# Initial credits on six cross-engine semaphores of the graph-attention kernel, with their wait values shifted to match and ScalarE's guard on the sloped buffer moved to another semaphore

A Trainium2 kernel in raw Bass, reviewed for correctness before it was run.

## The reference

~~~python
import numpy as np
import jax
import jax.numpy as jnp
def _softmax(x, axis=-1):
    return jax.nn.softmax(x, axis=axis)
def _gelu(x):
    return jax.nn.gelu(x, approximate=True)
def _silu(x):
    return jax.nn.silu(x)
def _sigmoid(x):
    return jax.nn.sigmoid(x)
def _layernorm(x, axis=-1, eps=1e-05):
    m = jnp.mean(x, axis=axis, keepdims=True)
    v = jnp.var(x, axis=axis, keepdims=True)
    return (x - m) / jnp.sqrt(v + eps)
def _scatter_add(tgt, idx, src, axis=0):
    return tgt.at[idx].add(src)
def _segment_sum(src, seg, n):
    return jax.ops.segment_sum(src, seg, n)
kernel_name = 'mk_adj_resnorm_d1_adj_r2_959adb'
def setup_inputs(seed: int=0):
    np.random.seed(seed)
    _w = jnp.asarray
    def _rec_inputs():
        import jax
        import jax.numpy as jnp
        _gk = jax.random.key(seed)
        x = -0.0002928 + 1 * jax.random.normal(jax.random.fold_in(_gk, 1), (8, 1024, 128), jnp.float32)
        _a = jax.random.bernoulli(jax.random.fold_in(_gk, 2), 0.015625, (8, 1024, 1024))
        adj = _a.astype(jnp.int32)
        return (x, adj)
    x, adj = _rec_inputs()
    def _L0_gnn_setup():
        import jax, jax.numpy as jnp
        import numpy as np
        LEAKY_SLOPE = 0.2
        NEG_INF = -9000000000000000.0
        def _edge_scores(h, a_k):
            e = jnp.einsum('bid,bjd->bij', h * a_k[:, 0], h)
            return jax.nn.leaky_relu(e, negative_slope=LEAKY_SLOPE)
        key = jax.random.key(seed)
        k1, k2, k3, k4, k5, k6 = jax.random.split(key, 6)
        B, N, D = (32, 256, 128)
        hidden = jax.random.normal(k1, (B, N, D), dtype=jnp.float32)
        adj = jax.random.randint(k2, (B, N, N), 0, 5, dtype=jnp.int32)
        a_0 = jax.random.normal(k3, (D, 1), dtype=jnp.float32)
        a_1 = jax.random.normal(k4, (D, 1), dtype=jnp.float32)
        a_2 = jax.random.normal(k5, (D, 1), dtype=jnp.float32)
        a_3 = jax.random.normal(k6, (D, 1), dtype=jnp.float32)
        return {'hidden': hidden, 'adj': adj, 'a_0': a_0, 'a_1': a_1, 'a_2': a_2, 'a_3': a_3}
    _L0_gnn_all = _L0_gnn_setup()
    _L0_gnn_in = {k: v for k, v in _L0_gnn_all.items() if k in ('a_0', 'a_1', 'a_2', 'a_3')}
    del _L0_gnn_all
    return {'x': x, 'adj': adj, 'L0_gnn_a_0': _L0_gnn_in['a_0'], 'L0_gnn_a_1': _L0_gnn_in['a_1'], 'L0_gnn_a_2': _L0_gnn_in['a_2'], 'L0_gnn_a_3': _L0_gnn_in['a_3']}
def reference(x, adj, L0_gnn_a_0, L0_gnn_a_1, L0_gnn_a_2, L0_gnn_a_3):
    import jax
    import jax.numpy as jnp
    def _L0_gnn_ref(hidden, adj, a_0, a_1, a_2, a_3):
        import jax, jax.numpy as jnp
        import numpy as np
        LEAKY_SLOPE = 0.2
        NEG_INF = -9000000000000000.0
        def _edge_scores(h, a_k):
            e = jnp.einsum('bid,bjd->bij', h * a_k[:, 0], h)
            return jax.nn.leaky_relu(e, negative_slope=LEAKY_SLOPE)
        h = hidden
        e_0 = _edge_scores(h, a_0)
        e_1 = _edge_scores(h, a_1)
        e_2 = _edge_scores(h, a_2)
        e_3 = _edge_scores(h, a_3)
        scores = jnp.where(adj == 1, e_0, NEG_INF)
        scores = jnp.where(adj == 2, e_1, scores)
        scores = jnp.where(adj == 3, e_2, scores)
        scores = jnp.where(adj == 4, e_3, scores)
        alpha = jax.nn.softmax(scores, axis=-1)
        return jnp.einsum('bij,bjd->bid', alpha, h)
    x = _layernorm(x + _L0_gnn_ref(x, adj, L0_gnn_a_0, L0_gnn_a_1, L0_gnn_a_2, L0_gnn_a_3), axis=-1)
    return x
_drawn_inputs = setup_inputs
def setup_inputs(seed=0):
    import zlib
    import numpy as np
    out = dict(_drawn_inputs(seed))
    spreads = {}
    factors = {}
    for name, (base, spread) in spreads.items():
        noise = np.random.default_rng([zlib.crc32(name.encode()), seed]).standard_normal(out[name].shape)
        drawn = base * np.exp(spread * noise) if base else spread * noise
        out[name] = jnp.asarray(drawn.astype(out[name].dtype))
    for name, factor in factors.items():
        out[name] = (out[name] * factor).astype(out[name].dtype)
    return out
~~~

## The kernel before

This version passed the check below.

~~~python
import concourse.bass as bass
from concourse import mybir
from contextlib import ExitStack
F32 = mybir.dt.float32
I32 = mybir.dt.int32
ALU = mybir.AluOpType
ACT = mybir.ActivationFunctionType
AX_X = mybir.AxisListType.X
P = 128
SLOPE = 0.2
NEG_INF = -9000000000000000.0
EPS = 1e-05
BANK = 512
KINDS = 4
def gnn_layer(nc, x, adj, a_all, out):
    B, N, D = x.shape
    T = N // P
    xd = x.rearrange("b (t p) d -> b p t d", p=P)
    adjd = adj.rearrange("b (t p) j -> b t p j", p=P)
    outd = out.rearrange("b (t p) d -> b t p d", p=P)
    ctx = ExitStack()
    with ctx:
        def sb(name, shape, dt=F32):
            return ctx.enter_context(nc.sbuf_tensor(name, shape, dt))
        def ps(name, shape, dt=F32):
            return ctx.enter_context(nc.psum_tensor(name, shape, dt))
        def sem(name):
            return ctx.enter_context(nc.semaphore(name))
        ident = sb("ident", [P, P])
        a_cols = sb("a_cols", [P, KINDS])
        g_x = sb("g_x", [P, T, D])
        g_hT = sb("g_hT", [P, N])
        g_ahT = sb("g_ahT", [P, KINDS, P])
        g_adj = sb("g_adj", [P, N], I32)
        g_is_kind = sb("g_is_kind", [P, KINDS, N], I32)
        g_sloped = sb("g_sloped", [P, N])
        g_leaky = sb("g_leaky", [P, N])
        g_scores = sb("g_scores", [P, N])
        g_probs = sb("g_probs", [P, N])
        g_probsT = sb("g_probsT", [P, T, P])
        g_small = sb("g_small", [P, 16])
        g_stats = sb("g_stats", [P, 6])
        g_y = sb("g_y", [P, D])
        g_o = sb("g_o", [P, D])
        ps_edges = ps("ps_edges", [P, N])
        ps_trans = ps("ps_trans", [P, T, P])
        ps_out = ps("ps_out", [P, BANK])
        ident_zeroed = sem("ident_zeroed")
        ident_ready = sem("ident_ready")
        a_loaded = sem("a_loaded")
        g_x_loaded = sem("g_x_loaded")
        g_adj_loaded = sem("g_adj_loaded")
        g_xT_ready = sem("g_xT_ready")
        g_hT_ready = sem("g_hT_ready")
        g_ahT_ready = sem("g_ahT_ready")
        g_dve_done = sem("g_dve_done")
        g_edges_ready = sem("g_edges_ready")
        g_sloped_ready = sem("g_sloped_ready")
        g_leaky_ready = sem("g_leaky_ready")
        g_selected = sem("g_selected")
        g_negmax_ready = sem("g_negmax_ready")
        g_probs_ready = sem("g_probs_ready")
        g_probsT_ready = sem("g_probsT_ready")
        g_probsT_copied = sem("g_probsT_copied")
        g_out_ready = sem("g_out_ready")
        g_var_ready = sem("g_var_ready")
        g_std_ready = sem("g_std_ready")
        g_o_ready = sem("g_o_ready")
        g_stored = sem("g_stored")
        block = ctx.enter_context(nc.Block())
        g_negmax = g_small[:, 0:1]
        g_sum = g_small[:, 1:2]
        g_rsum = g_small[:, 2:3]
        g_meanvar = g_small[:, 3:5]
        g_vareps = g_small[:, 5:6]
        g_std = g_small[:, 6:7]
        g_rstd = g_small[:, 7:8]
        def general_sync(sp):
            with sp.Fori(0, B) as b:
                sp.wait_ge(g_o_ready, b * T)
                sp.dma_start(g_x[:, :, :], xd[bass.ds(b, 1)].rearrange("a p t d -> (a p) t d")).then_inc(g_x_loaded, 16)
                with sp.Fori(0, T) as t:
                    sp.wait_ge(g_ahT_ready, b * T + t)
                    sp.dma_start(g_adj[:, :], adjd[bass.ds(b, 1), bass.ds(t, 1)].rearrange("a c p j -> (a c p) j")).then_inc(g_adj_loaded, 16)
                    sp.wait_ge(g_o_ready, b * T + t + 1)
                    sp.dma_start(outd[bass.ds(b, 1), bass.ds(t, 1)].rearrange("a c p d -> (a c p) d"), g_o[:, :]).then_inc(g_stored, 16)
            sp.wait_ge(g_stored, 16 * B * T)
        def general_tensor(pe):
            with pe.Fori(0, B) as b:
                pe.wait_ge(g_x_loaded, b * 16 + 16)
                pe.wait_ge(g_probsT_copied, b * T)
                for t in range(T):
                    last = pe.transpose(ps_trans[:, t, :], g_x[:, t, :], ident[:, :])
                last.then_inc(g_xT_ready, 1)
                pe.wait_ge(g_hT_ready, b + 1)
                pe.nop(nofuse=True)
                with pe.Fori(0, T) as t:
                    pe.wait_ge(g_ahT_ready, b * T + t + 1)
                    for k in range(KINDS):
                        pe.wait_ge(g_leaky_ready, (b * T + t) * KINDS + k)
                        for c in range(0, N, BANK):
                            last = pe.matmul(ps_edges[:, c:c + BANK], g_ahT[:, k, :], g_hT[:, c:c + BANK],
                                             start=True, stop=True)
                        last.then_inc(g_edges_ready, 1)
                    pe.wait_ge(g_probs_ready, b * T + t + 1)
                    for j in range(T):
                        last = pe.transpose(ps_trans[:, j, :], g_probs[:, j * P:(j + 1) * P], ident[:, :])
                    last.then_inc(g_probsT_ready, 1)
                    pe.wait_ge(g_probsT_copied, b * T + t + 1)
                    for j in range(T):
                        last = pe.matmul(ps_out[:, 0:D], g_probsT[:, j, :], g_x[:, j, :],
                                         start=(j == 0), stop=(j == T - 1))
                    last.then_inc(g_out_ready, 1)
        def general_scalar(act):
            with act.Fori(0, B * T) as g:
                for k in range(KINDS):
                    act.wait_ge(g_edges_ready, g * KINDS + k + 1)
                    act.wait_ge(g_selected, g * KINDS + k)
                    act.activation(g_sloped[:, :], ps_edges[:, :], ACT.Copy, scale=SLOPE).then_inc(g_sloped_ready, 1)
                act.wait_ge(g_negmax_ready, g + 1)
                act.wait_ge(g_probsT_ready, g)
                act.activation(g_probs[:, :], g_scores[:, :], ACT.Exp, bias=g_negmax,
                               accum_out=g_sum).then_inc(g_probs_ready, 1)
                act.wait_ge(g_var_ready, g + 1)
                act.activation(g_std, g_vareps, ACT.Sqrt).then_inc(g_std_ready, 1)
        def general_vector(dve):
            with dve.Fori(0, B) as b:
                dve.wait_ge(g_xT_ready, b + 1)
                dve.tensor_copy(g_hT[:, :], ps_trans[:, :, :].rearrange("p t d -> p (t d)")).then_inc(g_hT_ready, 1)
                dve.wait_ge(g_hT_ready, b + 1)
                dve.nop(nofuse=True)
                with dve.Fori(0, T) as t:
                    g = b * T + t
                    STEPS = 5
                    dve.wait_ge(g_adj_loaded, g * 16 + 16)
                    dve.memset(g_scores[:, :], NEG_INF)
                    for k in range(KINDS):
                        dve.tensor_scalar(g_ahT[:, k, :], g_hT[:, bass.ds(t * P, P)], a_cols[:, k:k + 1], None, ALU.mult)
                        last = dve.tensor_scalar(g_is_kind[:, k, :], g_adj[:, :], float(k + 1), None, ALU.is_equal)
                    last.then_inc(g_ahT_ready, 1)
                    dve.wait_ge(g_ahT_ready, g + 1)
                    for k in range(KINDS):
                        dve.wait_ge(g_sloped_ready, g * KINDS + k + 1)
                        dve.tensor_tensor(g_leaky[:, :], ps_edges[:, :], g_sloped[:, :], ALU.max).then_inc(g_leaky_ready, 1)
                        dve.wait_ge(g_leaky_ready, g * KINDS + k + 1)
                        dve.nop(nofuse=True)
                        dve.copy_predicated(g_scores[:, :], g_is_kind[:, k, :], g_leaky[:, :]).then_inc(g_selected, 1)
                        dve.wait_ge(g_selected, g * KINDS + k + 1)
                    dve.tensor_reduce(g_negmax, g_scores[:, :], axis=AX_X, op=ALU.max, negate=True).then_inc(g_negmax_ready, 1)
                    dve.wait_ge(g_probsT_ready, g + 1)
                    dve.tensor_copy(g_probsT[:, :, :], ps_trans[:, :, :]).then_inc(g_probsT_copied, 1)
                    dve.reciprocal(g_rsum, g_sum).then_inc(g_dve_done, 1)
                    dve.wait_ge(g_out_ready, g + 1)
                    dve.wait_ge(g_dve_done, g * STEPS + 1)
                    dve.scalar_tensor_tensor(g_y[:, :], ps_out[:, 0:D], g_rsum,
                                             g_x[:, bass.ds(t, 1), :].rearrange("p a d -> p (a d)"),
                                             op0=ALU.mult, op1=ALU.add).then_inc(g_dve_done, 1)
                    dve.wait_ge(g_dve_done, g * STEPS + 2)
                    dve.bn_stats(g_stats[:, :], g_y[:, :]).then_inc(g_dve_done, 1)
                    dve.wait_ge(g_dve_done, g * STEPS + 3)
                    dve.nop(nofuse=True)
                    dve.bn_aggr(g_meanvar, g_stats[:, :]).then_inc(g_dve_done, 1)
                    dve.wait_ge(g_dve_done, g * STEPS + 4)
                    dve.tensor_scalar(g_vareps, g_meanvar[:, 1:2], EPS, None, ALU.add).then_inc(g_var_ready, 1)
                    dve.wait_ge(g_std_ready, g + 1)
                    dve.reciprocal(g_rstd, g_std).then_inc(g_dve_done, 1)
                    dve.wait_ge(g_dve_done, g * STEPS + 5)
                    dve.wait_ge(g_stored, g * 16)
                    dve.tensor_scalar(g_o[:, :], g_y[:, :], g_meanvar[:, 0:1], g_rstd,
                                      ALU.subtract, ALU.mult).then_inc(g_o_ready, 1)
        @block.sync
        def _(sp):
            for k in range(KINDS):
                sp.dma_start(a_cols[:, k:k + 1], a_all[k]).then_inc(a_loaded, 16)
            general_sync(sp)
        @block.gpsimd
        def _(pool):
            pool.memset(ident[:, :], 0.0).then_inc(ident_zeroed, 1)
            pool.wait_ge(ident_zeroed, 1)
            pool.affine_select(out=ident[:, :], in_=ident[:, :], compare_op=ALU.not_equal, fill=1.0, base=0,
                               pattern=[[-1, P]], channel_multiplier=1).then_inc(ident_ready, 1)
        @block.tensor
        def _(pe):
            pe.wait_ge(ident_ready, 1)
            general_tensor(pe)
        @block.scalar
        def _(act):
            general_scalar(act)
        @block.vector
        def _(dve):
            dve.wait_ge(a_loaded, 16 * KINDS)
            general_vector(dve)
def kernel(x, adj, L0_gnn_a_0, L0_gnn_a_1, L0_gnn_a_2, L0_gnn_a_3):
    import numpy as np
    import concourse.bacc as bacc
    from concourse.bass_utils import run_bass_kernel_spmd
    given = {"x": x, "adj": adj, "a_0": L0_gnn_a_0, "a_1": L0_gnn_a_1, "a_2": L0_gnn_a_2, "a_3": L0_gnn_a_3}
    nc = bacc.Bacc("TRN2", target_bir_lowering=False, num_devices=1)
    arrays, aps = {}, {}
    for name, a in given.items():
        a = np.ascontiguousarray(a)
        arrays[f"in_{name}"] = a
        aps[name] = nc.dram_tensor(f"in_{name}", a.shape, mybir.dt.from_np(a.dtype), kind="ExternalInput").ap()
    out = nc.dram_tensor("out", arrays["in_x"].shape, mybir.dt.from_np(arrays["in_x"].dtype), kind="ExternalOutput").ap()
    gnn_layer(nc, aps["x"], aps["adj"], [aps[f"a_{k}"] for k in range(4)], out)
    r = run_bass_kernel_spmd(nc, [arrays], core_ids=[0])
    return r.results[0]["out"]
~~~

## The change

Semaphores that report a free buffer receive one credit before the loops start, so the first trip waits for a real count instead of zero. Each engine credits the semaphores that it or its DMA queue later increments, and every wait on them rises by the same amount. ScalarE now waits on `g_leaky_ready` instead of `g_selected` before it refills `g_sloped`, because the max that reads `g_sloped` is what frees it. The arithmetic and the data flow stay the same.

~~~diff
--- before.py
+++ after.py
@@ -75,56 +75,60 @@
         g_vareps = g_small[:, 5:6]
         g_std = g_small[:, 6:7]
         g_rstd = g_small[:, 7:8]
         def general_sync(sp):
+            sp.sem_inc(g_stored, 16)
             with sp.Fori(0, B) as b:
-                sp.wait_ge(g_o_ready, b * T)
+                sp.wait_ge(g_o_ready, b * T + 1)
                 sp.dma_start(g_x[:, :, :], xd[bass.ds(b, 1)].rearrange("a p t d -> (a p) t d")).then_inc(g_x_loaded, 16)
                 with sp.Fori(0, T) as t:
-                    sp.wait_ge(g_ahT_ready, b * T + t)
+                    sp.wait_ge(g_ahT_ready, b * T + t + 1)
                     sp.dma_start(g_adj[:, :], adjd[bass.ds(b, 1), bass.ds(t, 1)].rearrange("a c p j -> (a c p) j")).then_inc(g_adj_loaded, 16)
-                    sp.wait_ge(g_o_ready, b * T + t + 1)
+                    sp.wait_ge(g_o_ready, b * T + t + 2)
                     sp.dma_start(outd[bass.ds(b, 1), bass.ds(t, 1)].rearrange("a c p d -> (a c p) d"), g_o[:, :]).then_inc(g_stored, 16)
-            sp.wait_ge(g_stored, 16 * B * T)
+            sp.wait_ge(g_stored, 16 * B * T + 16)
         def general_tensor(pe):
+            pe.sem_inc(g_probsT_ready, 1)
             with pe.Fori(0, B) as b:
                 pe.wait_ge(g_x_loaded, b * 16 + 16)
-                pe.wait_ge(g_probsT_copied, b * T)
+                pe.wait_ge(g_probsT_copied, b * T + 1)
                 for t in range(T):
                     last = pe.transpose(ps_trans[:, t, :], g_x[:, t, :], ident[:, :])
                 last.then_inc(g_xT_ready, 1)
                 pe.wait_ge(g_hT_ready, b + 1)
                 pe.nop(nofuse=True)
                 with pe.Fori(0, T) as t:
-                    pe.wait_ge(g_ahT_ready, b * T + t + 1)
+                    pe.wait_ge(g_ahT_ready, b * T + t + 2)
                     for k in range(KINDS):
-                        pe.wait_ge(g_leaky_ready, (b * T + t) * KINDS + k)
+                        pe.wait_ge(g_leaky_ready, (b * T + t) * KINDS + k + 1)
                         for c in range(0, N, BANK):
                             last = pe.matmul(ps_edges[:, c:c + BANK], g_ahT[:, k, :], g_hT[:, c:c + BANK],
                                              start=True, stop=True)
                         last.then_inc(g_edges_ready, 1)
                     pe.wait_ge(g_probs_ready, b * T + t + 1)
                     for j in range(T):
                         last = pe.transpose(ps_trans[:, j, :], g_probs[:, j * P:(j + 1) * P], ident[:, :])
                     last.then_inc(g_probsT_ready, 1)
-                    pe.wait_ge(g_probsT_copied, b * T + t + 1)
+                    pe.wait_ge(g_probsT_copied, b * T + t + 2)
                     for j in range(T):
                         last = pe.matmul(ps_out[:, 0:D], g_probsT[:, j, :], g_x[:, j, :],
                                          start=(j == 0), stop=(j == T - 1))
                     last.then_inc(g_out_ready, 1)
         def general_scalar(act):
             with act.Fori(0, B * T) as g:
                 for k in range(KINDS):
                     act.wait_ge(g_edges_ready, g * KINDS + k + 1)
-                    act.wait_ge(g_selected, g * KINDS + k)
+                    act.wait_ge(g_leaky_ready, g * KINDS + k + 1)
                     act.activation(g_sloped[:, :], ps_edges[:, :], ACT.Copy, scale=SLOPE).then_inc(g_sloped_ready, 1)
                 act.wait_ge(g_negmax_ready, g + 1)
-                act.wait_ge(g_probsT_ready, g)
+                act.wait_ge(g_probsT_ready, g + 1)
                 act.activation(g_probs[:, :], g_scores[:, :], ACT.Exp, bias=g_negmax,
                                accum_out=g_sum).then_inc(g_probs_ready, 1)
                 act.wait_ge(g_var_ready, g + 1)
                 act.activation(g_std, g_vareps, ACT.Sqrt).then_inc(g_std_ready, 1)
         def general_vector(dve):
+            for credited in (g_o_ready, g_ahT_ready, g_leaky_ready, g_probsT_copied):
+                dve.sem_inc(credited, 1)
             with dve.Fori(0, B) as b:
                 dve.wait_ge(g_xT_ready, b + 1)
                 dve.tensor_copy(g_hT[:, :], ps_trans[:, :, :].rearrange("p t d -> p (t d)")).then_inc(g_hT_ready, 1)
                 dve.wait_ge(g_hT_ready, b + 1)
@@ -137,18 +141,18 @@
                     for k in range(KINDS):
                         dve.tensor_scalar(g_ahT[:, k, :], g_hT[:, bass.ds(t * P, P)], a_cols[:, k:k + 1], None, ALU.mult)
                         last = dve.tensor_scalar(g_is_kind[:, k, :], g_adj[:, :], float(k + 1), None, ALU.is_equal)
                     last.then_inc(g_ahT_ready, 1)
-                    dve.wait_ge(g_ahT_ready, g + 1)
+                    dve.wait_ge(g_ahT_ready, g + 2)
                     for k in range(KINDS):
                         dve.wait_ge(g_sloped_ready, g * KINDS + k + 1)
                         dve.tensor_tensor(g_leaky[:, :], ps_edges[:, :], g_sloped[:, :], ALU.max).then_inc(g_leaky_ready, 1)
-                        dve.wait_ge(g_leaky_ready, g * KINDS + k + 1)
+                        dve.wait_ge(g_leaky_ready, g * KINDS + k + 2)
                         dve.nop(nofuse=True)
                         dve.copy_predicated(g_scores[:, :], g_is_kind[:, k, :], g_leaky[:, :]).then_inc(g_selected, 1)
                         dve.wait_ge(g_selected, g * KINDS + k + 1)
                     dve.tensor_reduce(g_negmax, g_scores[:, :], axis=AX_X, op=ALU.max, negate=True).then_inc(g_negmax_ready, 1)
-                    dve.wait_ge(g_probsT_ready, g + 1)
+                    dve.wait_ge(g_probsT_ready, g + 2)
                     dve.tensor_copy(g_probsT[:, :, :], ps_trans[:, :, :]).then_inc(g_probsT_copied, 1)
                     dve.reciprocal(g_rsum, g_sum).then_inc(g_dve_done, 1)
                     dve.wait_ge(g_out_ready, g + 1)
                     dve.wait_ge(g_dve_done, g * STEPS + 1)
@@ -164,9 +168,9 @@
                     dve.tensor_scalar(g_vareps, g_meanvar[:, 1:2], EPS, None, ALU.add).then_inc(g_var_ready, 1)
                     dve.wait_ge(g_std_ready, g + 1)
                     dve.reciprocal(g_rstd, g_std).then_inc(g_dve_done, 1)
                     dve.wait_ge(g_dve_done, g * STEPS + 5)
-                    dve.wait_ge(g_stored, g * 16)
+                    dve.wait_ge(g_stored, g * 16 + 16)
                     dve.tensor_scalar(g_o[:, :], g_y[:, :], g_meanvar[:, 0:1], g_rstd,
                                       ALU.subtract, ALU.mult).then_inc(g_o_ready, 1)
         @block.sync
         def _(sp):
~~~

## The check

The check is the build for the chip, then a run in the instruction-level simulator with its race detector on. The run must end, and the outputs must be finite and agree with the reference within bounds. The ways it can end:

A. it passes
B. a data race: two accesses to the same memory (SBUF, PSUM or DRAM) that nothing orders, a PSUM bank conflict among them
C. a semaphore race: a wait that different increments can meet, or an increment or clear that is not ordered with a wait and can change what the wait sees
D. deadlock or hang: instructions wait on each other for ever, whether the build finds the cycle, the simulator stops, or the run times out
E. NaN or inf turns up in an output or on the way
F. wrong values: finite, but they differ from the reference by more than the check allows
G. a read of memory that was never written or still holds another tile's data, or an access out of bounds
H. the build refuses the kernel: no space, an operand or instruction that the hardware rules do not allow, or a check of the builder such as low-precision accumulation
I. the chip stops the program with an error

## The review, before the run

Here B = 8, T = 8 and KINDS = 4, so there are 64 tiles and 256 kind steps.

**ScalarE's changed guard.** This is the only edge that really changed. `g_sloped` is written by ACT and read only by `dve.tensor_tensor(g_leaky, ps_edges, g_sloped, ALU.max)`, which increments `g_leaky_ready`. With the credit, `act.wait_ge(g_leaky_ready, g * KINDS + k + 1)` means that g·4+k maxes have finished. For g = 0, k = 1 the value 2 is the credit plus the max of kind 0, so the overwrite is ordered.

The dropped `g_selected` wait covered `copy_predicated`, which touches `g_scores`, `g_is_kind` and `g_leaky`. ACT touches only `g_scores` among these, in Exp. Exp follows `g_negmax_ready`, and DVE waits for each `g_selected` before that reduce.

**PSUM `ps_edges`.** The Trainium skill ("PSUM — Partial Sum Buffer") says that ACT and DVE reads of one bank also collide. ACT reads kind k after `g_edges_ready`, and DVE reads it after `g_sloped_ready`. PE rewrites it after `g_leaky_ready >= (b*T+t)*KINDS + k + 1`, which is the max of the previous kind. ACT's next read needs PE's next matmuls. All three engines stay in turn.

**Counts, semaphore by semaphore.**
- `g_leaky_ready`: 1 + 256. PE and ACT use +1 for the previous step; DVE's own wait is +2 for the current one.
- `g_ahT_ready`: 1 + 64. SP waits `b*T+t+1` before reloading `g_adj`; PE waits +2, and DVE waits `g + 2`.
- `g_o_ready`: 1 + 64. SP waits `b*T + 1` before reloading `g_x` and `b*T + t + 2` before a store.
- `g_probsT_ready`: 1 + 64. ACT waits `g + 1` before rewriting `g_probs`; DVE waits `g + 2` before reading `ps_trans`.
- `g_probsT_copied`: 1 + 64. PE waits `b*T + 1` at batch start and +2 before the output matmuls.
- `g_stored`: 16 + 1024. DVE waits `g*16 + 16`, and the last wait is 1040.

Every wait on these six semaphores was shifted. A missed one would let a reader run one tile early; none is left.

**Which increment can meet a wait.** Each credit is consumed before the next increment of its semaphore can occur.
- `g_o_ready`: SP needs 1 before loading `g_x`, on which everything later depends.
- `g_ahT_ready`: SP needs 1 before loading `g_adj`, and DVE needs `g_adj_loaded` before its own increment.
- `g_leaky_ready`: PE needs 1 before the first edges, which the first max needs.
- `g_probsT_copied`: PE needs 1 before the first transposes.
- `g_probsT_ready`: ACT needs 1 before Exp, and PE's probs transposes need `g_probs_ready`.
- `g_stored`: DVE needs 16 before the first `g_o`, which the first store needs.

The increments of each semaphore therefore form a chain, even if the sequencer's increment and the engine's are treated as separate.

**Startup cycle.** SP issues the four `a_cols` loads before it waits for `g_o_ready`. DVE waits `a_loaded` 64 and then gives its four credits. PE waits only for `ident_ready` before its own credit. ACT first waits on edges. Nothing closes a loop.

**Least trusted place.** `sp.sem_inc(g_stored, 16)` puts a sequencer increment on a semaphore used by DMA. The Trainium skill ("DMA: Bandwidth & Descriptors") asks for a dedicated semaphore that is 0 at first DMA use, and this one stands at 16.

The danger the page explains is partial counts from overlapping DMAs. Here DVE waits for all earlier stores before rewriting `g_o`, and SP needs that new `g_o_ready`, so only one store is in flight. All thresholds are multiples of 16 and need its full count. A tool that enforced the literal rule could still object.

**Unchanged and safe.** `g_probsT` is refilled only after `g_out_ready` of the previous tile. `g_x` is reloaded only after the batch's last `g_o`. `ps_trans` is rewritten only after `g_hT_ready` or `g_probsT_copied`. Shapes, dtypes, initial writes and numerics are as in the version that passed.

Chances: A 0.85, B 0.03, C 0.05, D 0.02, E 0.005, F 0.01, G 0.005, H 0.025, I 0.005.

Forecast: A.

## The result

The version passed the check.

## Which parts matter

Each of these was run through the same check:

- the change without its part at lines 79 to 91 (from `with sp.Fori(0, B) as b:`) of the kernel before: read memory that it had not written, or went out of bounds ("RuntimeError: Attempt to read data for sbuf tensor g_o (id: 21) accessed memory that's uninitialized")
- the change without its part at lines 98 to 109 (from `pe.wait_ge(g_ahT_ready, b * T + t + 1)`) of the kernel before: failed with a data race ("RaceCondition: Single-core race (core 0) / WRITE(g_ahT) without proper synchronization with prior op READ(g_ahT) which is PE instruction #10, but this WRITE is only synchronized with PE instructions through #8. / Prior Instruction I-158 :  PE Matmult out=[dt.float32@ps_edges_set+512:[[1024, 128], [1, 512]]] in=[dt.float32@g_hT_set+512:[[1024, 128], [1, 512]], dt.float32@g_ahT_set:[[512, 128], [1, 128]]] start_tensor_calc=True stop_tensor_calc=True tile_size=(128, 128) tile_position=(0, 0)  update:S[g_edges_ready]++1")
- the change without its part at lines 118 to 121 (from `act.wait_ge(g_selected, g * KINDS + k)`) of the kernel before: passed the check

## Why

The change is an offset applied on both sides. A credit raises a count by one (by 16 for `g_stored`), and every wait on that count rises by the same amount. The offset cancels only where both sides moved, and two runs with a part left out show what can happen when they do not.

**SP's store of `g_o`.** `sp.wait_ge(g_o_ready, b * T + t + 2)` asks the first store for two counts: the credit from `dve.sem_inc(credited, 1)` and the first final `tensor_scalar` into `g_o`. In the run without the part at lines 79 to 91, this wait was back at `b * T + t + 1`. For b = 0, t = 0 it needs 1, which the credit alone supplies. SP then stored `g_o` before anything had written it, and the tool reported an uninitialised read of `g_o`.

That run also lost the credits to `g_stored` and `g_probsT_ready`. By count, ACT's first `act.wait_ge(g_probsT_ready, g + 1)`, which stands before the Exp that PE's increment needs, could then never be met, nor DVE's `g + 2` behind it; the run stopped earlier.

**PE's entry to a tile.** `pe.wait_ge(g_ahT_ready, b * T + t + 2)` orders the edge matmuls after DVE's writes of `g_ahT`. In the run without lines 98 to 109 the first tile's wait needed 1, again met by the credit. The race names a PE matmul reading `g_ahT` and a DVE write ordered only behind PE instruction #8.

If that numbering counts PE engine instructions from the start, the eight transposes of `g_x` are #1 to #8. The kind-0 matmuls at c = 0 and c = 512 are #9 and #10, which fits the printed operands at offset 512. DVE is ordered behind the transposes through `g_xT_ready` and behind nothing later.

**PE's rewrite of `ps_edges`.** `pe.wait_ge(g_leaky_ready, (b * T + t) * KINDS + k + 1)` holds kind k back until the previous max has read the banks. One count less would allow kind k − 1's max to be still pending. Its shift was left out together with that of the previous wait, so no run isolates it.

**ACT's two waits.** The run without lines 118 to 121 passed, so neither edit there is needed to pass the check.
- The old `act.wait_ge(g_selected, g * KINDS + k)` is still correct, because `g_selected` got no credit. It is merely later than `g_leaky_ready`, since each `copy_predicated` follows its max.
- The old `act.wait_ge(g_probsT_ready, g)` is one count too weak by itself, yet harmless. ACT also waits `g_negmax_ready` at `g + 1`. DVE reaches that reduce only after its own `g_probsT_ready` wait in the previous tile, which covers PE's transposes of the old `g_probs`.

The new guard on `g_sloped` is sufficient: its only reader is the max, and the max increments `g_leaky_ready`. The full change passed with it.

**Other waits covered by program order.** SP's reload of `g_x` at `b*T + 1` (for b > 0) asks for what SP already awaited before the previous batch's last store. PE's `g_probsT_copied` wait at batch start repeats its last wait inside the tile loop. By the code these could stay unshifted without a data race; not run one at a time.

**Not settled.** The parts left out are groups of lines, so the runs do not say for each wait whether it is needed. The semaphore-race side rests on the full change having passed. A run without the DVE credits, or with the final `g_stored` wait alone at its old value, is not shown.

## On a chip

The simulator accepted a sequencer credit of 16 on `g_stored` before any store used it; the Trainium skill ("DMA: Bandwidth & Descriptors") asks for a DMA semaphore to be 0 at its first DMA use. By the code only one store is in flight at a time and every threshold needs its full 16, so partial counts should not matter, but no chip run is shown.

## The review in hindsight

The forecast was right. The deciding step was the count table, semaphore by semaphore, with credit and wait side by side. It set SP's store at `b*T + t + 2` and PE at +2 on `g_ahT_ready`, and two of the runs with a part left out break at those places.

The `g_sloped` argument also holds: the buffer's only reader is the max that increments `g_leaky_ready`.

One sentence is too broad: "A missed one would let a reader run one tile early; none is left." ACT's `g_probsT_ready` wait left at `g` passed the check, because `g_negmax_ready` already carries that order through DVE's own wait. The review listed the ACT wait as the guard of `g_probs` without asking whether another edge implied it.

The least trusted place, the credit on `g_stored`, raised no objection from the tool.

## What to carry to other kernels

When a semaphore gets an initial credit, list every wait on it in every engine and check the first trip with numbers: a wait left at the old value can be met by the credit alone. Here that gave a store of a buffer never written in one run and a race on a matmul operand in another. Separate the waits that alone carry an order from those implied by another wait, on the same engine or through another, since leaving one of the second kind unshifted passed the check. When a guard moves to another semaphore, name every reader of the buffer and confirm that the increment comes with or after the completion of the last one.
